# Addressing and issue of the indirect stores for the compacted edge table and the self-loop table

A Trainium2 kernel in Tile, reviewed for correctness before it was run.

## The reference

~~~python
import numpy as np
import jax
import jax.numpy as jnp
def _softmax(x, axis=-1):
    return jax.nn.softmax(x, axis=axis)
def _gelu(x):
    return jax.nn.gelu(x, approximate=True)
def _silu(x):
    return jax.nn.silu(x)
def _sigmoid(x):
    return jax.nn.sigmoid(x)
def _layernorm(x, axis=-1, eps=1e-05):
    m = jnp.mean(x, axis=axis, keepdims=True)
    v = jnp.var(x, axis=axis, keepdims=True)
    return (x - m) / jnp.sqrt(v + eps)
def _scatter_add(tgt, idx, src, axis=0):
    return tgt.at[idx].add(src)
def _segment_sum(src, seg, n):
    return jax.ops.segment_sum(src, seg, n)
kernel_name = 'mk_gnn_preln_d2_gnn_r8_c01074'
def setup_inputs(seed: int=0):
    np.random.seed(seed)
    _w = jnp.asarray
    def _rec_inputs():
        import jax
        import jax.numpy as jnp
        _gk = jax.random.key(seed)
        x = -0.0005121 + 1.001 * jax.random.normal(jax.random.fold_in(_gk, 1), (12500, 64), jnp.float32)
        _s = jax.random.randint(jax.random.fold_in(_gk, 2), (100000,), 0, 12500, jnp.int32)
        _d = jax.random.randint(jax.random.fold_in(_gk, 3), (100000,), 0, 12500, jnp.int32)
        _loop = jnp.arange(12500, dtype=jnp.int32)
        src = jnp.concatenate([_s, _d, _loop])
        dst = jnp.concatenate([_d, _s, _loop])
        _o = jnp.argsort(dst, stable=True)
        src = src[_o]
        dst = dst[_o]
        edge_attr_8 = 0.000398945 + 1.00003 * jax.random.normal(jax.random.fold_in(_gk, 12), (212500, 8), jnp.float32)
        edge_type_16 = jax.random.randint(jax.random.fold_in(_gk, 14), (212500,), 0, 16, jnp.int32)
        return (x, src, dst, edge_attr_8, edge_type_16)
    x, src, dst, edge_attr_8, edge_type_16 = _rec_inputs()
    def _L0_gnn_setup():
        import jax, jax.numpy as jnp
        import numpy as np
        N_NODES = 6250
        N_EDGES = 100000
        D_IN = 64
        D_OUT = 64
        NUM_RELS = 16
        key = jax.random.key(seed)
        k1, k2, k3, k4, k5 = jax.random.split(key, 5)
        feat = jax.random.normal(k1, (N_NODES, D_IN), dtype=jnp.float32)
        weight = jax.random.normal(k2, (NUM_RELS, D_IN, D_OUT), dtype=jnp.float32) * 0.05
        src = jax.random.randint(k3, (N_EDGES,), 0, N_NODES, dtype=jnp.int32)
        dst = jax.random.randint(k4, (N_EDGES,), 0, N_NODES, dtype=jnp.int32)
        etypes = jax.random.randint(k5, (N_EDGES,), 0, NUM_RELS, dtype=jnp.int32)
        return {'feat': feat, 'weight': weight, 'src': src, 'dst': dst, 'etypes': etypes}
    _L0_gnn_all = _L0_gnn_setup()
    _L0_gnn_in = {k: v for k, v in _L0_gnn_all.items() if k in ('weight',)}
    del _L0_gnn_all
    def _L1_gnn_setup():
        import jax, jax.numpy as jnp
        import numpy as np
        N_NODES = 6250
        E_EDGES = 100000
        IN_F = 64
        OUT_F = 64
        EDGE_F = 8
        key = jax.random.key(seed)
        ks = jax.random.split(key, 6)
        x = jax.random.normal(ks[0], (N_NODES, IN_F), dtype=jnp.float32)
        edge_index = jax.random.randint(ks[1], (2, E_EDGES), 0, N_NODES, dtype=jnp.int64)
        edge_attr = jax.random.normal(ks[2], (E_EDGES, EDGE_F), dtype=jnp.float32)
        fan_in1 = 2 * IN_F + EDGE_F
        W1 = jax.random.normal(ks[3], (fan_in1, OUT_F), dtype=jnp.float32) / np.sqrt(fan_in1)
        b1 = jnp.zeros((OUT_F,), dtype=jnp.float32)
        W2 = jax.random.normal(ks[4], (OUT_F, OUT_F), dtype=jnp.float32) / np.sqrt(OUT_F)
        b2 = jnp.zeros((OUT_F,), dtype=jnp.float32)
        return {'x': x, 'edge_index': edge_index, 'edge_attr': edge_attr, 'W1': W1, 'b1': b1, 'W2': W2, 'b2': b2}
    _L1_gnn_all = _L1_gnn_setup()
    _L1_gnn_in = {k: v for k, v in _L1_gnn_all.items() if k in ('W1', 'b1', 'W2', 'b2')}
    del _L1_gnn_all
    return {'x': x, 'src': src, 'dst': dst, 'edge_attr_8': edge_attr_8, 'edge_type_16': edge_type_16, 'L0_gnn_weight': _L0_gnn_in['weight'], 'L1_gnn_W1': _L1_gnn_in['W1'], 'L1_gnn_b1': _L1_gnn_in['b1'], 'L1_gnn_W2': _L1_gnn_in['W2'], 'L1_gnn_b2': _L1_gnn_in['b2']}
def reference(x, src, dst, edge_attr_8, edge_type_16, L0_gnn_weight, L1_gnn_W1, L1_gnn_b1, L1_gnn_W2, L1_gnn_b2):
    import jax
    import jax.numpy as jnp
    def _L0_gnn_ref(feat, weight, src, dst, etypes):
        import jax, jax.numpy as jnp
        import numpy as np
        N_NODES = 6250
        N_EDGES = 100000
        D_IN = 64
        D_OUT = 64
        NUM_RELS = 16
        num_rels = weight.shape[0]
        h_src = feat[src]
        msg = jnp.zeros((h_src.shape[0], weight.shape[2]), dtype=feat.dtype)
        for r in range(num_rels):
            mask = etypes == r
            msg = msg + h_src * mask[:, None].astype(feat.dtype) @ weight[r]
        out = jax.ops.segment_sum(msg, dst, num_segments=feat.shape[0])
        return out
    def _L1_gnn_ref(x, edge_index, edge_attr, W1, b1, W2, b2):
        import jax, jax.numpy as jnp
        import numpy as np
        N_NODES = 6250
        E_EDGES = 100000
        IN_F = 64
        OUT_F = 64
        EDGE_F = 8
        src, dst = (edge_index[0], edge_index[1])
        msg_input = jnp.concatenate([x[src], x[dst], edge_attr], axis=1)
        h = jax.nn.relu(msg_input @ W1 + b1)
        msg = h @ W2 + b2
        out = jax.ops.segment_sum(msg, dst, num_segments=x.shape[0])
        return out
    edge_index = jnp.stack([src, dst])
    h = jnp.maximum(_layernorm(x, axis=-1), 0.0)
    x = x + _L0_gnn_ref(h, L0_gnn_weight, src, dst, edge_type_16)
    h = jnp.maximum(_layernorm(x, axis=-1), 0.0)
    x = x + _L1_gnn_ref(h, edge_index, edge_attr_8, L1_gnn_W1, L1_gnn_b1, L1_gnn_W2, L1_gnn_b2)
    return x
_drawn_inputs = setup_inputs
def setup_inputs(seed=0):
    import zlib
    import numpy as np
    out = dict(_drawn_inputs(seed))
    spreads = {'L1_gnn_b1': (0.0, 0.1), 'L1_gnn_b2': (0.0, 0.1)}
    factors = {}
    for name, (base, spread) in spreads.items():
        noise = np.random.default_rng([zlib.crc32(name.encode()), seed]).standard_normal(out[name].shape)
        drawn = base * np.exp(spread * noise) if base else spread * noise
        out[name] = jnp.asarray(drawn.astype(out[name].dtype))
    for name, factor in factors.items():
        out[name] = (out[name] * factor).astype(out[name].dtype)
    return out
~~~

## The kernel before

This version passed the check below.

Parts that the change does not touch are left out, as marked.

~~~python
from contextlib import ExitStack, contextmanager
import numpy as np
import concourse.bacc as bacc
import concourse.bass as bass
import concourse.tile as tile
from concourse import mybir
from concourse._compat import with_exitstack
from concourse.bass_utils import run_bass_kernel_spmd
from concourse.masks import make_identity, make_upper_triangular
F32 = mybir.dt.float32
BF16 = mybir.dt.bfloat16
I32 = mybir.dt.int32
AF = mybir.ActivationFunctionType
ALU = mybir.AluOpType
AX = mybir.AxisListType
ENG = mybir.EngineType
PSUM = bass.MemoryType.PSUM
DRAM = bass.MemoryType.DRAM
P = 128
N = 12500
D = 64
R = 16
EA = 8
E = 212500
EPS = 1e-5
NB = -(-N // P)
LB = 14
assert NB % LB == 0
XB = LB
FRONT = (6, 14, 14, 14, 14, 14, 12, 6, 4)
assert sum(FRONT) == NB
NJ = NB
NT = 1664
EP = NT * P
PAD_DST = N
DA = D + 1
G = 4
W = 40
WT = 12
RW = R * WT
RH = R // 2
HW = RH * WT
AHEAD = 128
AHEAD2 = AHEAD + 28
NGR = NT // G
NTR = -(-E // P)
NTC = -(-(E - N) // P)
NGC = -(-NTC // G)
ROW = 208
WIN = 224
CL = 202
PARTS = EP // (P * ROW)
RAWG = 8
RAWT = RAWG * G
RAWE = RAWT * P
CUT = 28
SHIFT = RAWG - CUT // G
NG1 = NGC + SHIFT
UPTO = [0, 188, 384, 580, 776, 972, 1168, 1364, 2 * -(-NTC // 2)]
PMAX = max(b - a for a, b in zip(UPTO, UPTO[1:]))
EC = EP - N + P * 8 // 5 + 7
LROW = 416
LWIN = 672
LN = 32
LPARTS = EP // (P * LROW)
LOOPS_UPTO = [0, 2560, 5632, 8704, NB * P]
SRC = 1 << 14
MOVE = 1 << 19
L1_PE, L1_ADD = (2, 1), (5, 2)
L2_Z, L2_HID, L2_PE, L2_ADD = (3, 1), (4, 1), (6, 1), (9, 1)
BEGIN = 8
# ... lines 72 to 77 left out
NW = NB * P + W
BS = 2
GS2 = 17
SLACK = 2
SN = BS * P
NFIN = NB // BS + 1
BLOCKS = [(BS * k, BS) for k in range(NFIN - 2)] + [(NB - 2, 1), (NB - 1, 1)]
NREG = NFIN - 3
FIN = [-(-GS2 * (k + 1) // 2) + SLACK - 1 for k in range(NREG)] + [408, 412, NGR - 1]
STEP = [sum(f < g for f in FIN) for g in range(NGR)]
# ... lines 88 to 109 left out
LEAST, MOST = bounds()
WE = W + EA
EARLY = 4
NBW = 6
RG = 8
RB = 4
NCH = 8
NG = NT // P
SB = 8
NS = -(-((EP + NB * (P - 1)) // P) // SB) * SB
NSB = NS // SB
CH = 17
assert NSB % CH == 0
JT = -(-NS // P)
REC = 4 + EA
def bc(ap, axis, n, shape):
    return ap.unsqueeze(axis).to_broadcast(shape)
@with_exitstack
def gnn_kernel(
    ctx: ExitStack, tc, x, src, dst, etype, attr, src_t, dst_t, attr_t, rows_c, rows_l, raw_c, raw_f, first, last, step_t, step_c, least, most, w_rel, w1, b1, w2, b2, out
):
    nc = tc.nc
    V, S, G_, T = nc.vector, nc.scalar, nc.gpsimd, nc.tensor
    keep = ctx.enter_context(tc.tile_pool(name="keep", bufs=1))
    dram = ctx.enter_context(tc.tile_pool(name="dram", bufs=1, space=DRAM))
    h_rows = dram.tile([NB * P, D], F32, name="h_rows")
    a_rows = dram.tile([NB * P, D], F32, name="a_rows")
    a_early = dram.tile([NB * P, D], F32, name="a_early")
    b_rows = dram.tile([NW, D], F32, name="b_rows")
    dst_l = dram.tile([NGR, G * P], BF16, name="dst_l")
    edges_c = dram.tile([EC * 2, 1], I32, name="edges_c")
    t_loop = dram.tile([NB * P, 1], F32, name="t_loop")
    ident = keep.tile([P, P], F32, name="ident")
    make_identity(nc, ident)
    iota_n = keep.tile([P, P], F32, name="iota_n")
    G_.iota(iota_n, pattern=[[1, P]], base=0, channel_multiplier=0, allow_small_or_imprecise_dtypes=True)
    eps = keep.tile([P, 1], F32, name="eps")
    V.memset(eps, EPS)
    x_sb = keep.tile([P, NB * D], F32, name="x_sb")
# ... lines 149 to 156 left out
    flag = keep.tile([1, 1], I32, name="flag")
    NCK = 3 * PARTS + 4 * LPARTS + 4
    odds = keep.tile([P, NCK], F32, name="odds")
    V.memset(odds, 0.0)
    odds_of = iter([odds[:, k : k + 1] for k in range(NCK)])
    iota_s = keep.tile([P, RW], F32, name="iota_s")
    G_.iota(iota_s, pattern=[[1, RW]], base=0, channel_multiplier=0, allow_small_or_imprecise_dtypes=True)
    neg_w = keep.tile([W, 1], F32, name="neg_w")
    G_.iota(neg_w, pattern=[[0, 1]], base=0, channel_multiplier=-1, allow_small_or_imprecise_dtypes=True)
    def stats(pool, x_b, nb, name):
        st = pool.tile([P, nb, 6], F32, name=f"{name}_st")
        mv = pool.tile([P, nb, 2], F32, name=f"{name}_mv")
        rs = pool.tile([P, 2, nb], F32, name=f"{name}_rs")
# ... lines 170 to 176 left out
    def layer_norm(pool, b0, nb, name):
        shape = [P, nb, D]
        mv, rs = stats(pool, x3[:, b0 : b0 + nb, :], nb, name)
        h = pool.tile(shape, F32, name=f"{name}_h")
# ... lines 181 to 183 left out
    def load_front(pool):
        xf = pool.tile([P, NJ, D], F32, name="xf", bufs=1)
# ... lines 186 to 188 left out
        for k, nb in enumerate(FRONT):
            j0 = sum(FRONT[:k])
            for p0, p1 in ((0, P - 16), (P - 16, P - 1)):
# ... lines 192 to 194 left out
                )
        return xf
    def front(pool, xf):
        for k, nb in enumerate(FRONT):
# ... lines 199 to 201 left out
            off = pool.tile([P, nb], F32, name="r_off")
# ... lines 203 to 206 left out
            if on_s < nb:
                v = slice(on_s, nb)
                shape = [P, nb - on_s, D]
                V.tensor_tensor(x_b[:, v, :], x_b[:, v, :], bc(mv[:, v, 0], 2, D, shape), op=ALU.subtract)
                V.scalar_tensor_tensor(x_b[:, v, :], x_b[:, v, :], 0.0, bc(rs[:, v], 2, D, shape), op0=ALU.max, op1=ALU.mult)
            nc.sync.dma_start(h_rows.rearrange("(p j) c -> p j c", p=P)[:, j0 : j0 + nb, :], x_b)
            yield last
    def in_order():
        with ExitStack() as c2:
            own = c2.enter_context(tc.tile_pool(name="own", bufs=1))
            land = c2.enter_context(tc.tile_pool(name="land", bufs=14))
            c3 = c2.enter_context(ExitStack())
            prep = c3.enter_context(tc.tile_pool(name="prep", bufs=2))
# ... lines 220 to 226 left out
            class InOrder:
                def __init__(self, engine):
                    self.engine = engine
                def __getattr__(self, name):
                    def issue(*args, **kw):
                        with behind(self.engine):
                            last_ins[self.engine] = getattr(self.engine, name)(*args, **kw)
                        return last_ins[self.engine]
                    return issue
            V_, S_, T_, Q_, P_ = (InOrder(e) for e in (V, S, T, nc.sync, G_))
            def load_rows(c, Q):
                firsts = first_of(rows_c[c], Q)
                w = prep.tile([P, 3, WIN + 1], I32, name="c_in")
                Q.dma_start(w, rows_c[c])
                return w, firsts
            def first_of(rows, Q):
                d = prep.tile([P // 2, 2], I32, name="r_first")
                Q.dma_start(d, rows[:, 0, :1].rearrange("(h p) o -> p (h o)", h=2))
                return d
            c4 = c3.enter_context(ExitStack())
            fr = c4.enter_context(tc.tile_pool(name="front", bufs=2))
            raw = own.tile([P, 4, RAWT], I32, name="raw")
            nc.sync.dma_start(raw, raw_c)
            raw_rows = [own.tile([P, 2, G, D], F32, name=f"raw_rows{k}") for k in range(RAWG // 2)]
            raw_tiles = iter(range(RAWT))
            def gather_raw(n):
                for _, k in zip(range(n), raw_tiles):
                    g, i = divmod(k, G)
                    P_.indirect_dma_start(
                        out=raw_rows[g // 2][:, g % 2, i, :],
                        out_offset=None,
                        in_=x[:, :],
                        in_offset=bass.IndirectOffsetOnAxis(ap=raw[:, 3, k : k + 1], axis=0),
                    )
                return ()
            rows_0 = load_rows(0, nc.sync)
            xf = load_front(fr)
            tables = [own.tile([P, RH, SN + AHEAD], F32, name=f"table{k}") for k in range(2)]
            src_c = own.tile([P, UPTO[-1]], I32, name="src_c")
            rsel = own.tile([P, RH], F32, name="rsel")
            G_.iota(rsel, pattern=[[2, RH]], base=0, channel_multiplier=0, allow_small_or_imprecise_dtypes=True)
            V.tensor_single_scalar(rsel[D:], rsel[D:], 1.0, op=ALU.add)
            place_c = own.tile([P // 2, PARTS, 2], F32, name="place_c")
            G_.iota(
                place_c,
                pattern=[[P * ROW, PARTS], [ROW, 2]],
                base=0,
                channel_multiplier=2 * ROW,
                allow_small_or_imprecise_dtypes=True,
            )
            place_t = prep.tile([PMAX // 2, 2, P], F32, name="t_place", bufs=1)
            G_.iota(place_t, pattern=[[P, 2], [1, P]], base=0, channel_multiplier=2 * P, allow_small_or_imprecise_dtypes=True)
            none = own.tile([1, NB * P - N], F32, name="none")
            G_.memset(none, -1.0)
            wrel = own.tile([P, RH, D], F32, name="wrel")
            local = own.tile([P, NT], F32, name="local")
            sums = [own.tile([DA, SN + AHEAD2], F32, name=f"sums{k}") for k in range(2)]
            first_row = own.tile([1, NGR], I32, name="first_row")
            src_i = own.tile([P, NT], I32, name="src_i")
            place_row = own.tile([1, NGR], I32, name="place_row")
            w1ab = own.tile([P, 2, D], F32, name="w1ab")
            b1_bc = own.tile([P, D], F32, name="b1_bc")
            w2b = own.tile([DA, D], F32, name="w2b")
            b_win = [own.tile([WE, D], F32, name=f"b_win{k}") for k in range(NBW)]
            NHID = 6
            hid = [own.tile([P, G, DA], F32, name=f"hid{k}") for k in range(NHID)]
            for t in hid:
                G_.memset(t[:, :, D:], 1.0)
            ident_2 = own.tile([P, D], F32, name="ident_2")
            V_.tensor_tensor(ident_2, ident[:, :D], ident[:, D:], op=ALU.add)
            zero = own.tile([P, D], F32, name="zero")
            G_.memset(zero, 0.0)
            a_last = own.tile([P, 2, D], F32, name="a_last")
            last_n = own.tile([P, 2], F32, name="last_n")
            G_.iota(last_n, pattern=[[P, 2]], base=(NB - 2) * P, channel_multiplier=1, allow_small_or_imprecise_dtypes=True)
            def weights():
                for k in range(2):
# ... lines 304 to 326 left out
            def local_targets():
                n = NGR // RB
                d = prep.tile([n, RB, G * P], I32, name="local_d", bufs=1)
                f = prep.tile([n, RB], I32, name="local_f", bufs=1)
                o = prep.tile([n, RB, G * P], BF16, name="local_o", bufs=1)
# ... lines 332 to 334 left out
                for g in range(RB):
                    V_.tensor_tensor(o[:, g, :], d[:, g, :], f[:, g : g + 1].to_broadcast([n, G * P]), op=ALU.subtract)
                    yield
                Q_.dma_start(dst_l.rearrange("(n g) e -> n g e", n=n), o)
                Q_.dma_start(src_i, src_t)
                for t in sums:
                    V_.memset(t, 0.0)
                V_.tensor_scalar(first_row, first_row, 0.0, float(N), op0=ALU.max, op1=ALU.min)
                V_.tensor_tensor(place_row, first_row, place_row, op=ALU.subtract)
                yield
                V_.tensor_scalar(place_row, place_row, 0.0, float(SN + AHEAD2 - W), op0=ALU.max, op1=ALU.min)
                yield
            def sources_of_last(of, pool):
                for g in of:
                    s_bc = pool.tile([P, G * P], I32, name="s_bc", bufs=1)
                    Q_.dma_start(s_bc, src[g * G * P : (g + 1) * G * P].unsqueeze(0).to_broadcast([P, G * P]))
                    yield from rest(8)
                    for k in range(2):
                        V_.tensor_scalar(of_last[g][k], s_bc, last_n[:, k : k + 1], None, op0=ALU.is_equal)
                        yield
            of_last = []
            def locals_of(c):
                n = NT // NCH
                cs = slice(c * n, (c + 1) * n)
                d = prep.tile([P, n], I32, name="local_e", bufs=1)
                f = prep.tile([P, n // G], I32, name="local_w", bufs=1)
# ... lines 361 to 363 left out
                V_.tensor_tensor(
                    local[:, cs].rearrange("p (g k) -> p g k", k=G),
                    d.rearrange("p (g k) -> p g k", k=G),
                    bc(f, 2, G, [P, n // G, G]),
                    op=ALU.subtract,
                )
                yield
            def compact(c, rows, V, rest):
                d0 = prep.tile([P, 1], F32, name="c_d0")
                few = prep.tile([P, 1], F32, name="c_few")
                rows, firsts = rows
                at = prep.tile([P // 2, 2], F32, name="c_at")
                to = prep.tile([P // 2, 2], I32, name="c_to")
                f = prep.tile([P, 3, WIN + 1], F32, name="c_f", bufs=1)
                v = prep.tile([P, WIN], I32, name="c_v", bufs=1)
                move = prep.tile([P, WIN], I32, name="c_move", bufs=1)
                w = prep.tile([P, CL, 2], I32, name="c_out")
                dst_w, src_w, typ_w = rows[:, 0, :], rows[:, 1, :WIN], rows[:, 2, :WIN]
                past, m, word = f[:, 0, :], f[:, 1, :WIN], f[:, 2, :WIN]
                V.tensor_copy(d0, dst_w[:, :1])
                V.tensor_scalar(past, dst_w, d0, None, op0=ALU.subtract)
                yield
                V.tensor_tensor(m, past[:, 1:], past[:, :WIN], op=ALU.is_equal)
                V.tensor_tensor(m, m, past[:, :WIN], op=ALU.mult)
                yield
                V.tensor_scalar(word, typ_w, 1.0, 0.0, op0=ALU.add, op1=ALU.max)
                V.tensor_scalar(word, word, float(R + 1), float(SRC), op0=ALU.min, op1=ALU.mult)
                yield
                V.tensor_tensor(word, word, src_w, op=ALU.add)
                V.scalar_tensor_tensor(v, m, float(MOVE), word, op0=ALU.mult, op1=ALU.add)
                yield
                V.tensor_single_scalar(next(odds_of), past[:, WIN - 1 : WIN], float(WIN - 1 - CL), op=ALU.is_gt)
                V.tensor_single_scalar(few, past[:, ROW : ROW + 1], float(ROW - CL), op=ALU.is_lt)
                V.scalar_tensor_tensor(
                    next(odds_of), dst_w[:, ROW : ROW + 1], float(N), few, op0=ALU.is_lt, op1=ALU.mult
                )
                V.tensor_tensor(at, place_c[:, c, :], firsts, op=ALU.subtract)
                V.tensor_scalar(at, at, 0.0, float(EC - CL), op0=ALU.max, op1=ALU.min)
                V.tensor_single_scalar(to, at, 2.0, op=ALU.mult)
                yield
                for k in range(5):
# ... lines 405 to 410 left out
                yield
                V.tensor_scalar(w[:, :, 1], move[:, :CL], d0, None, op0=ALU.add)
                yield from rest(8)
                yield from store(edges_c, to, w.rearrange("p c k -> p (c k)"), rest)
            def store(table, to, rows, rest, pause=16):
                for half in range(2):
                    P_.indirect_dma_start(
                        out=table[:, :],
                        out_offset=bass.IndirectOffsetOnAxis(ap=to[:, half : half + 1], axis=0),
                        in_=rows[half * P // 2 : (half + 1) * P // 2],
                        in_offset=None,
                    )
                    yield from rest(pause)
            raw_code = own.tile([P, RAWT], F32, name="raw_code")
            raw_places = own.tile([1, RAWT], I32, name="raw_places")
            def codes_raw():
                f = prep.tile([P, RAWT], I32, name="raw_f", bufs=1)
                row = prep.tile([1, RAWT], I32, name="raw_r", bufs=1)
                even = prep.tile([P, RAWT], I32, name="raw_e", bufs=1)
                rel = prep.tile([P, RAWT], I32, name="raw_t", bufs=1)
                d = prep.tile([P, RAWT], F32, name="raw_d", bufs=1)
                ok = prep.tile([P, RAWT], F32, name="raw_ok", bufs=1)
                bad = prep.tile([P, RAWT], F32, name="raw_bad", bufs=1)
                Q_.dma_start(f, raw_f.unsqueeze(0).to_broadcast([P, RAWT]))
                Q_.dma_start(row, raw_f.unsqueeze(0))
                dst_r, next_r, typ_r = raw[:, 0], raw[:, 1], raw[:, 2]
                V_.tensor_scalar(rel, typ_r, 1.0, 0.0, op0=ALU.add, op1=ALU.max)
                V_.tensor_single_scalar(rel, rel, float(R + 1), op=ALU.min)
                V_.tensor_single_scalar(even, rel, 1, op=ALU.bitwise_and)
                yield
# ... lines 441 to 443 left out
                yield
                V_.tensor_tensor(d, dst_r, f, op=ALU.subtract)
                V_.scalar_tensor_tensor(bad, d, float(WT), d, op0=ALU.is_ge, op1=ALU.mult, accum_out=next(odds_of))
                V_.scalar_tensor_tensor(d, rel, float(WT // 2), d, op0=ALU.mult, op1=ALU.add)
# ... lines 448 to 451 left out
                yield
                V_.tensor_scalar(raw_places, row, 0.0, float(SN + AHEAD - WT), op0=ALU.max, op1=ALU.min)
                yield
            def rows_raw(k):
                n = 2 * G
                r = raw_rows[k].rearrange("p a g d -> p (a g) d")
                st = prep.tile([P, n, 6], F32, name="raw_st")
                mv = prep.tile([P, n, 2], F32, name="raw_mv")
                rs = prep.tile([P, 3, n], F32, name="raw_rs")
# ... lines 461 to 471 left out
            def load_loops(q):
                w = prep.tile([P, 3, LWIN + 1], I32, name="l_in", bufs=1)
                Q_.dma_start(w, rows_l[q])
                return w, first_of(rows_l[q], Q_)
            def loops(q, rows, pauses=(8, 16)):
                d0 = prep.tile([P, 1], F32, name="l_d0")
                few = prep.tile([P, 1], F32, name="l_few")
                rows, firsts = rows
                to = prep.tile([P // 2, 2], I32, name="l_to")
                f = prep.tile([P, 4, LWIN + 1], F32, name="l_f", bufs=1)
                top = prep.tile([P, LN], F32, name="l_top")
                top_i = prep.tile([P, LN], I32, name="l_top_i")
                dst_w, src_w, typ_w = rows[:, 0, :], rows[:, 1, :LWIN], rows[:, 2, :LWIN]
                past, ends, key, typ = f[:, 0, :], f[:, 1, :LWIN], f[:, 2, :LWIN], f[:, 3, :LWIN]
                V_.tensor_copy(d0, dst_w[:, :1])
                V_.tensor_scalar(past, dst_w, d0, None, op0=ALU.subtract)
                yield
                V_.tensor_tensor(ends, past[:, 1:], past[:, :LWIN], op=ALU.subtract)
                yield
                V_.tensor_scalar(typ, typ_w, 1.0, 0.0, op0=ALU.add, op1=ALU.max)
                yield
                V_.tensor_scalar(key, past[:, :LWIN], -32.0, 32.0 * 64, op0=ALU.mult, op1=ALU.add)
                yield
                V_.scalar_tensor_tensor(key, typ, float(R + 1), key, op0=ALU.min, op1=ALU.add)
                yield
                V_.scalar_tensor_tensor(key, ends, 1.0, key, op0=ALU.is_equal, op1=ALU.mult)
# ... lines 498 to 507 left out
                )
                V_.tensor_single_scalar(next(odds_of), past[:, LROW : LROW + 1], float(LN), op=ALU.is_gt)
                V_.tensor_single_scalar(few, past[:, LWIN:], float(LN), op=ALU.is_lt)
                V_.scalar_tensor_tensor(next(odds_of), dst_w[:, LWIN:], float(N), few, op0=ALU.is_lt, op1=ALU.mult)
                V_.tensor_scalar(to, firsts, 0.0, float(NB * P - LN), op0=ALU.max, op1=ALU.min)
                yield
                for k in range(0, LN, 8):
                    V_.max(out=top[:, k : k + 8], in_=key)
                    yield
                    if k + 8 < LN:
                        V_.match_replace(out=key, in_to_replace=top[:, k : k + 8], in_values=key, imm_value=0.0)
                        yield
                V_.tensor_copy(top_i, top)
                V_.tensor_single_scalar(top_i, top_i, 31, op=ALU.bitwise_and)
                V_.tensor_scalar(top, top_i, -1.0, None, op0=ALU.add)
                yield from rest(pauses[0])
                yield from store(t_loop, to, top, rest, pauses[1])
                stored.append(q)
                yield
            stored = []
            def load_tiles(c, Q):
                b0, b1 = UPTO[c], UPTO[c + 1]
                n = b1 - b0
                q = prep.tile([PMAX // 2, 2, P, 2], I32, name="t_in")
                row = prep.tile([1, 2, PMAX], I32, name="t_row", bufs=1)
# ... lines 533 to 535 left out
                Q.dma_start(row[:, 1, :n], step_c[b0:b1].unsqueeze(0))
                return q, row
            def codes(c, q, row, psA, V, S, T, rest):
                b0, nt = UPTO[c], UPTO[c + 1] - UPTO[c]
                n = nt // 2
                i_ = prep.tile([PMAX // 2, 3, 2, P], I32, name="t_i", bufs=1)
                f = prep.tile([PMAX // 2, 3, 2, P], F32, name="t_f", bufs=1)
                most = prep.tile([PMAX // 2, 1], F32, name="t_most")
                code = prep.tile([P, PMAX], F32, name="code")
                places = prep.tile([1, PMAX], I32, name="places")
# ... lines 546 to 554 left out
                yield
                V.tensor_single_scalar(sf, low, float(N - 1), op=ALU.min)
                V.tensor_single_scalar(even, rel, 1, op=ALU.bitwise_and)
                yield
                V.tensor_tensor(d, q[:n, :, :, 1], bc(first_d, 2, P, [n, 2, P]), op=ALU.subtract)
                V.tensor_tensor(most[:n], d[:, 0, P - 1 :], d[:, 1, P - 1 :], op=ALU.max)
                V.tensor_single_scalar(next(odds_of)[:n], most[:n], float(WT), op=ALU.is_ge)
                yield
# ... lines 563 to 579 left out
                turned = psA.tile([P, 2, 2, PMAX // 2], F32, name="hT", bufs=1)
# ... lines 581 to 594 left out
            def gather(table, idx, g, last):
                t = land.tile([P, G, D], F32, name="rows")
# ... lines 597 to 606 left out
            def relations(code, k, n):
                off = wk.tile([P, G, RW], BF16, name="off_r")
                oh = wk.tile([P, G, RW], F32, name="oh_r", bufs=L1_PE[0] + 2)
# ... lines 610 to 626 left out
            def finish(k, psA):
# ... lines 628 to 632 left out
                turned = psA.tile([P, BS * P + BS * D], F32, name="pT", bufs=1)
# ... lines 634 to 647 left out
                both = wk.tile([P, BS * P], F32, name="both", bufs=1)
# ... lines 649 to 655 left out
                st = wk.tile([P, nb, 6], F32, name="s_st")
                mv = wk.tile([P, nb, 2], F32, name="s_mv")
                rs = wk.tile([P, 2, nb], F32, name="s_rs")
                h = wk.tile([P, nb, D], F32, name="s_h")
# ... lines 660 to 670 left out
                hT_p = psA.tile([P, P], F32, name="pab", bufs=2)
# ... lines 672 to 674 left out
                hT = wk.tile([P, P], F32, name="hT")
                S_.copy(hT[:rows, :], hT_p[:rows, :])
                yield from rest(2)
                ab = wk.tile([P, 2, BS, D], F32, name="ab")
                pabs = []
                for i in range(nb):
                    pab = psA.tile([P, 2, D], F32, name="pab", bufs=2)
# ... lines 682 to 703 left out
            def some(t, at, b0, n, psA):
# ... lines 705 to 708 left out
                h = prep.tile([P, BS, D], F32, name="b_h", bufs=3)
                rel = prep.tile([P, BS * P], F32, name="b_rel", bufs=3)
# ... lines 711 to 714 left out
                turned = psA.tile([P, BS * P], F32, name="hT", bufs=1)
# ... lines 716 to 737 left out
            def verdict(psA):
                span = prep.tile([NGR // G, 2, G], I32, name="v_span", bufs=1)
                bad = prep.tile([NGR // G, G], F32, name="v_bad", bufs=1)
                lim = prep.tile([1, 2, 2, max(len(LEAST), len(MOST))], I32, name="v_lim", bufs=1)
                bad_l = prep.tile([1, max(len(LEAST), len(MOST))], F32, name="v_bad_l", bufs=1)
                count = prep.tile([P, 1], F32, name="v_count", bufs=1)
                one = prep.tile([P, 1], F32, name="v_one", bufs=1)
# ... lines 745 to 763 left out
                all_p = psA.tile([1, 1], F32, name="pab", bufs=2)
# ... lines 765 to 798 left out
            def first_layer(psA, loops_0):
# ... lines 800 to 837 left out
                for it in range(NG1 - RAWG + L1_ADD[1]):
# ... lines 839 to 869 left out
                    for g in now:
                        pa_of[g] = psA.tile([P, G, HW], F32, name="pa", bufs=4)
# ... lines 872 to 898 left out
            def results(k, ps):
                (b0, nb), t = BLOCKS[k], sums[k % 2]
                po = ps.tile([P, BS, D], F32, name="po", bufs=1)
# ... lines 902 to 905 left out
                o = wk2.tile([P, BS, D], F32, name="o", bufs=3)
# ... lines 907 to 918 left out
            def second_layer(ps):
                iota_p = ps.tile([P, W], F32, name="iota_p", bufs=1)
# ... lines 921 to 925 left out
                for it in range(NGR + L2_ADD[1]):
                    g = it
                    if g < NGR:
                        if g % RG == 0:
                            at_b.update(enumerate(windows(first_row, g, PAD_DST, Q_), g))
                        if g % RB == 0:
                            local_bc = wk2.tile([W, RB * G * P], BF16, name="local_bc", bufs=3)
# ... lines 933 to 936 left out
                            of_edges = wk2.tile([WE, RB * G * P], F32, name="of_edges", bufs=3)
# ... lines 938 to 940 left out
                        if n:
                            bw = b_win[g % NBW]
                            Q_.dma_start(bw[:W, :], b_rows[bass.ds(at_b.pop(g), W), :])
                            if g == 1:
                                for _ in range(2, EARLY):
                                    t = wk2.tile([P, 2, G * P], F32, name="of_last", bufs=EARLY - 2)
# ... lines 947 to 949 left out
                            if g % 2 == 0:
                                cols = slice(g % RB * G * P, (g % RB + 2) * G * P)
                                off = wk2.tile([W, 2 * G * P], BF16, name="off")
                                S_.activation(off, local_bc[:, cols], AF.Abs, bias=neg_w)
                                S_.activation(of_edges[:W, cols], off, AF.Relu, bias=1.0, scale=-1.0)
                                pz = ps.tile([P, 2, G, D], F32, name="pz", bufs=4)
# ... lines 956 to 968 left out
                    for g in of_z.get(it, []):
                        n = n_of[g]
                        if n:
                            hid_of[g] = wk2.tile([P, G, D], F32, name="z", bufs=3)
                            V_.tensor_tensor(hid_of[g][:, :n, :], pz_of.pop(g)[:, :n, :], a_of.pop(g)[:, :n, :], op=ALU.add)
                    for g in of_hid.get(it, []):
                        n = n_of[g]
                        if n:
# ... lines 977 to 979 left out
                            oh_of[g] = wk2.tile([P, G, W], F32, name="oh", bufs=5)
# ... lines 981 to 986 left out
                    for g in of_pe.get(it, []):
                        n = n_of[g]
                        if n:
                            if g % 4 == 0:
                                pa = ps.tile([DA, 4, W], F32, name="pa", bufs=2)
# ... lines 992 to 1012 left out
            with tc.tile_pool(name="own_ps1", bufs=1, space=PSUM) as psA:
# ... lines 1014 to 1032 left out
                wk = c3.enter_context(tc.tile_pool(name="first_wk", bufs=2))
                first_layer(psA, loops_0)
            c3.close()
            wk2 = c2.enter_context(tc.tile_pool(name="second_wk", bufs=2))
            last_ins.clear()
            with tc.tile_pool(name="own_ps2", bufs=1, space=PSUM) as psB:
                second_layer(psB)
    def in_any_order():
        for b0 in range(0, NB, XB):
            load_x(b0, nc.sync)
        with ExitStack() as c0:
            rel_rows = dram.tile([NB * P, R * D], F32, name="rel_rows")
            rel_table = rel_rows.rearrange("n (r d) -> (n r) d", r=R)
            recs = dram.tile([P * NS, REC], I32, name="recs")
            blk_dram = dram.tile([2, P * JT], I32, name="blk_dram")
            recs_by_part = recs.rearrange("(p j) w -> p (j w)", p=P)
            early = c0.enter_context(tc.tile_pool(name="early", bufs=1))
            blk_row = early.tile([1, 2, P * JT], I32, name="blk_row")
            with ExitStack() as c1:
                big = c1.enter_context(tc.tile_pool(name="p1big", bufs=1))
                wk = c1.enter_context(tc.tile_pool(name="p1wk", bufs=2))
                ps1 = c1.enter_context(tc.tile_pool(name="p1ps1", bufs=1, space=PSUM))
                ps2 = c1.enter_context(tc.tile_pool(name="p1ps2", bufs=2, space=PSUM))
                upper = big.tile([P, P], BF16, name="upper")
                make_upper_triangular(nc, upper, val=1.0, diag=False)
                ones = big.tile([P, P], BF16, name="ones")
                V.memset(ones, 1.0)
                pick = big.tile([P, 2 * P - 1], BF16, name="pick")
                V.memset(pick, 0.0)
                V.memset(pick[:, P - 1 : P], 1.0)
                iota_b = big.tile([P, NB], BF16, name="iota_b")
                G_.iota(iota_b, pattern=[[1, NB]], base=0, channel_multiplier=0, allow_small_or_imprecise_dtypes=True)
                wrel = big.tile([D, R, D], F32, name="wrel")
                nc.scalar.dma_start(wrel, w_rel.rearrange("r i o -> i r o"))
                dst_i = big.tile([P, NT], I32, name="dst_i")
                src_i = big.tile([P, NT], I32, name="src_i")
                typ_i = big.tile([P, NT], I32, name="typ_i")
# ... lines 1070 to 1072 left out
                tmp_i = big.tile([P, NT], I32, name="tmp_i")
                hi = big.tile([P, NT], BF16, name="hi")
                lo = big.tile([P, NT], F32, name="lo")
# ... lines 1076 to 1079 left out
                ok = big.tile([P, NT], F32, name="ok")
                typ_f = big.tile([P, NT], F32, name="typ_f")
                row_f = big.tile([P, NT], F32, name="row_f")
# ... lines 1083 to 1089 left out
                fill = big.tile([P, NS // SB, REC], I32, name="fill")
# ... lines 1091 to 1095 left out
                OB = 16
                def one_hot(t0):
                    oh = wk.tile([P, OB, NB], BF16, name="oh", bufs=3)
# ... lines 1099 to 1105 left out
                cnt = big.tile([P, NG, NB], BF16, name="cnt")
                for g in range(NG):
                    pc = ps1.tile([P, NB], F32, name="pc")
# ... lines 1109 to 1113 left out
                pt = ps1.tile([P, NB], F32, name="pc")
                for g in range(NG):
                    T.matmul(pt, lhsT=ones, rhs=cnt[:, g, :], start=(g == 0), stop=(g == NG - 1))
                tot = big.tile([P, 4, NB], F32, name="tot")
                tot_i = big.tile([P, NB], I32, name="tot_i")
# ... lines 1119 to 1126 left out
                jt = big.tile([P, JT], F32, name="jt")
                G_.iota(jt, pattern=[[1, JT]], base=0, channel_multiplier=JT, allow_small_or_imprecise_dtypes=True)
                ends = big.tile([P, JT, NB], F32, name="ends")
                V.tensor_tensor(ends, bc(jt, 2, NB, [P, JT, NB]), bc(tot[:, 2, :], 1, JT, [P, JT, NB]), op=ALU.is_ge)
                blk = big.tile([P, JT], F32, name="blk")
                V.tensor_reduce(blk, ends, axis=AX.X, op=ALU.add)
                blk_i = big.tile([P, 2, JT], I32, name="blk_i")
# ... lines 1134 to 1137 left out
                offs = big.tile([P, NG, NB], F32, name="offs")
                for g in range(NG):
                    po = ps1.tile([P, NB], F32, name="pc")
# ... lines 1141 to 1144 left out
                LB = 14
                hs = {}
                def relation_products(b):
# ... lines 1148 to 1150 left out
                    hT_p = ps1.tile([D, P], F32, name="hT_p")
                    T.transpose(hT_p, h[:, b % LB, :], ident)
                    hT = wk.tile([D, P], F32, name="hT")
                    S.copy(hT, hT_p)
                    pr = ps1.tile([P, R * D], F32, name="pr")
# ... lines 1156 to 1164 left out
                    rows = wk.tile([P, R * D], F32, name="rows", bufs=3)
# ... lines 1166 to 1168 left out
                CB = 13
                n_batches = NT // OB
                for q in range(n_batches):
                    t0 = q * OB
                    if q % CB == 0:
                        cs = slice(t0, t0 + CB * OB)
                        at = wk.tile([P, CB * OB, EA], F32, name="at")
                        nc.scalar.dma_start(at, attr.rearrange("(p j) w -> p j w", p=P)[:, cs, :])
                        rec = wk.tile([P, CB * OB, REC], I32, name="rec")
# ... lines 1178 to 1183 left out
                    slot = wk.tile([P, OB], F32, name="slot")
                    for half in range(2):
                        pp = ps2.tile([P, 2, 512], F32, name="pp")
# ... lines 1187 to 1204 left out
                        sel = wk.tile([P, 2, 4 * NB], F32, name="sel")
# ... lines 1206 to 1217 left out
                    si = wk.tile([P, 4, OB], I32, name="si", bufs=4)
# ... lines 1219 to 1234 left out
            def load_records(pool, c):
                t = pool.tile([P, CH * SB, REC], I32, name="rc")
# ... lines 1237 to 1239 left out
            def targets(pool, rc, j0):
                oh = pool.tile([P, SB, P], F32, name="ohn", bufs=2)
# ... lines 1242 to 1248 left out
            def gather(pool, table, rc, j0, col):
                t = pool.tile([P, SB, D], F32, name="rows_of", bufs=4)
# ... lines 1251 to 1268 left out
            with ExitStack() as c2:
                wk = c2.enter_context(tc.tile_pool(name="p2wk", bufs=2))
                ps = c2.enter_context(tc.tile_pool(name="p2ps", bufs=3, space=PSUM))
                for sb in range(NSB):
# ... lines 1273 to 1277 left out
                    pa = ps.tile([P, SB, D], F32, name="pa")
# ... lines 1279 to 1284 left out
            late = c0.enter_context(tc.tile_pool(name="late", bufs=1))
            b_sb = late.tile([P, NB * D], F32, name="b_sb")
            agg = late.tile([P, NB * DA], F32, name="agg")
            V.memset(agg, 0.0)
            w1ab = late.tile([D, 2, D], F32, name="w1ab")
            nc.scalar.dma_start(w1ab, w1[: 2 * D].rearrange("(k i) o -> i k o", k=2))
            w1c = late.tile([SB * EA, SB, D], F32, name="w1c")
# ... lines 1292 to 1294 left out
            b1_bc = late.tile([P, D], F32, name="b1_bc")
            nc.scalar.dma_start(b1_bc, b1.unsqueeze(0).to_broadcast([P, D]))
            w2b = late.tile([DA, D], F32, name="w2b")
            nc.scalar.dma_start(w2b[:D, :], w2)
            nc.scalar.dma_start(w2b[D:DA, :], b2.unsqueeze(0))
            with ExitStack() as c3:
                wk = c3.enter_context(tc.tile_pool(name="p3wk", bufs=2))
                ps = c3.enter_context(tc.tile_pool(name="p3ps", bufs=2, space=PSUM))
                LB = 14
                for b0 in range(0, NB, LB):
                    h = layer_norm(wk, b0, LB, "s")
                    a_st = wk.tile([P, LB, D], F32, name="a_st")
                    for b in range(0, LB, 2):
                        hT_p = ps.tile([D, 2, P], F32, name="hT_p")
                        for k in range(2):
                            T.transpose(hT_p[:, k, :], h[:, b + k, :], ident)
                        hT = wk.tile([D, 2, P], F32, name="hT")
                        S.copy(hT, hT_p)
                        pab = ps.tile([P, 2, 2, D], F32, name="pab")
# ... lines 1314 to 1329 left out
            with ExitStack() as c4:
                wk = c4.enter_context(tc.tile_pool(name="p4wk", bufs=2))
                ps1 = c4.enter_context(tc.tile_pool(name="p4ps1", bufs=1, space=PSUM))
                ps = c4.enter_context(tc.tile_pool(name="p4ps", bufs=2, space=PSUM))
                hid = [wk.tile([P, SB, DA], F32, name=f"hid{k}", bufs=1) for k in range(3)]
                for t in hid:
                    V.memset(t, 1.0)
                for sb in range(NSB):
# ... lines 1338 to 1342 left out
                    atT_p = ps1.tile([SB * EA, P], F32, name="atT_p")
                    at8 = wk.tile([P, SB, EA], F32, name="at8")
                    S.copy(at8, rc[:, j0 : j0 + SB, 4:].bitcast(F32))
                    T.transpose(atT_p, at8.rearrange("p j w -> p (j w)"), ident)
                    atT = wk.tile([SB * EA, P], F32, name="atT")
                    S.copy(atT, atT_p)
                    ohT = wk.tile([P, SB, P], F32, name="ohT")
                    for q in range(2):
                        ohT_p = ps.tile([P, 4, P], F32, name="ohT_p")
# ... lines 1352 to 1355 left out
                    pz = ps1.tile([P, SB, D], F32, name="pz")
# ... lines 1357 to 1359 left out
                    z = wk.tile([P, SB, D], F32, name="z")
# ... lines 1361 to 1364 left out
                    for q in range(2):
                        pg = ps.tile([P, 4, DA], F32, name="pg")
# ... lines 1367 to 1371 left out
            with ExitStack() as c5:
                wk = c5.enter_context(tc.tile_pool(name="p5wk", bufs=3))
                ps = c5.enter_context(tc.tile_pool(name="p5ps", bufs=2, space=PSUM))
                LB = 7
                for b0 in range(0, NB, LB):
                    po = ps.tile([P, LB, D], F32, name="po")
                    for b in range(LB):
                        at = (b0 + b) * DA
                        gT_p = ps.tile([DA, P], F32, name="gT_p")
                        T.transpose(gT_p, agg[:, at : at + DA], ident)
                        gT = wk.tile([DA, P], F32, name="gT")
                        S.copy(gT, gT_p)
                        T.matmul(po[:, b, :], lhsT=gT, rhs=w2b, start=True, stop=True)
                    o = wk.tile([P, LB, D], F32, name="o")
# ... lines 1386 to 1396 left out
def kernel(x, src, dst, edge_attr_8, edge_type_16, L0_gnn_weight, L1_gnn_W1, L1_gnn_b1, L1_gnn_W2, L1_gnn_b2):
# ... lines 1398 to 1405 left out
    src_p, typ_p, attr_p = padded(src, 0, len(dst_p)), padded(edge_type_16, -1, len(dst_p)), padded(edge_attr_8, 0)
    def rows(parts, row, width):
        order = np.arange(parts * P).reshape(parts, P // 2, 2).transpose(0, 2, 1).reshape(-1)
        at = order[:, None] * row + np.arange(width + 1)
# ... lines 1410 to 1447 left out
    aps = {
        name: nc.dram_tensor(f"in_{name}", a.shape, mybir.dt.from_np(a.dtype), kind="ExternalInput").ap()
        for name, a in arrays.items()
    }
    out = nc.dram_tensor("out_0", (N, D), F32, kind="ExternalOutput").ap()
# ... lines 1453 to 1457 left out
~~~

## The change

Each part of the compacted edge list and of the self-loop types goes to DRAM with one 128-row indirect store instead of two 64-row stores. The row offsets come straight from `d0`, the first target already held per partition, with `place_c` laid out as one value per partition in the even-then-odd row order of the host arrays. This removes the small `first_of` loads, halves the number of Pool-issued scatters, and drops one pause per part.

~~~diff
--- before.py
+++ after.py
@@ -234,16 +234,11 @@
                         return last_ins[self.engine]
                     return issue
             V_, S_, T_, Q_, P_ = (InOrder(e) for e in (V, S, T, nc.sync, G_))
             def load_rows(c, Q):
-                firsts = first_of(rows_c[c], Q)
                 w = prep.tile([P, 3, WIN + 1], I32, name="c_in")
                 Q.dma_start(w, rows_c[c])
-                return w, firsts
-            def first_of(rows, Q):
-                d = prep.tile([P // 2, 2], I32, name="r_first")
-                Q.dma_start(d, rows[:, 0, :1].rearrange("(h p) o -> p (h o)", h=2))
-                return d
+                return w
             c4 = c3.enter_context(ExitStack())
             fr = c4.enter_context(tc.tile_pool(name="front", bufs=2))
             raw = own.tile([P, 4, RAWT], I32, name="raw")
             nc.sync.dma_start(raw, raw_c)
@@ -265,16 +260,17 @@
             src_c = own.tile([P, UPTO[-1]], I32, name="src_c")
             rsel = own.tile([P, RH], F32, name="rsel")
             G_.iota(rsel, pattern=[[2, RH]], base=0, channel_multiplier=0, allow_small_or_imprecise_dtypes=True)
             V.tensor_single_scalar(rsel[D:], rsel[D:], 1.0, op=ALU.add)
-            place_c = own.tile([P // 2, PARTS, 2], F32, name="place_c")
-            G_.iota(
-                place_c,
-                pattern=[[P * ROW, PARTS], [ROW, 2]],
-                base=0,
-                channel_multiplier=2 * ROW,
-                allow_small_or_imprecise_dtypes=True,
-            )
+            place_c = own.tile([P, PARTS], F32, name="place_c")
+            for h in range(2):
+                G_.iota(
+                    place_c[h * D :][:D],
+                    pattern=[[P * ROW, PARTS]],
+                    base=h * ROW,
+                    channel_multiplier=2 * ROW,
+                    allow_small_or_imprecise_dtypes=True,
+                )
             place_t = prep.tile([PMAX // 2, 2, P], F32, name="t_place", bufs=1)
             G_.iota(place_t, pattern=[[P, 2], [1, P]], base=0, channel_multiplier=2 * P, allow_small_or_imprecise_dtypes=True)
             none = own.tile([1, NB * P - N], F32, name="none")
             G_.memset(none, -1.0)
@@ -370,11 +366,10 @@
                 yield
             def compact(c, rows, V, rest):
                 d0 = prep.tile([P, 1], F32, name="c_d0")
                 few = prep.tile([P, 1], F32, name="c_few")
-                rows, firsts = rows
-                at = prep.tile([P // 2, 2], F32, name="c_at")
-                to = prep.tile([P // 2, 2], I32, name="c_to")
+                at = prep.tile([P, 1], F32, name="c_at")
+                to = prep.tile([P, 1], I32, name="c_to")
                 f = prep.tile([P, 3, WIN + 1], F32, name="c_f", bufs=1)
                 v = prep.tile([P, WIN], I32, name="c_v", bufs=1)
                 move = prep.tile([P, WIN], I32, name="c_move", bufs=1)
                 w = prep.tile([P, CL, 2], I32, name="c_out")
@@ -396,9 +391,9 @@
                 V.tensor_single_scalar(few, past[:, ROW : ROW + 1], float(ROW - CL), op=ALU.is_lt)
                 V.scalar_tensor_tensor(
                     next(odds_of), dst_w[:, ROW : ROW + 1], float(N), few, op0=ALU.is_lt, op1=ALU.mult
                 )
-                V.tensor_tensor(at, place_c[:, c, :], firsts, op=ALU.subtract)
+                V.tensor_tensor(at, place_c[:, c : c + 1], d0, op=ALU.subtract)
                 V.tensor_scalar(at, at, 0.0, float(EC - CL), op0=ALU.max, op1=ALU.min)
                 V.tensor_single_scalar(to, at, 2.0, op=ALU.mult)
                 yield
                 for k in range(5):
@@ -412,16 +407,15 @@
                 V.tensor_scalar(w[:, :, 1], move[:, :CL], d0, None, op0=ALU.add)
                 yield from rest(8)
                 yield from store(edges_c, to, w.rearrange("p c k -> p (c k)"), rest)
             def store(table, to, rows, rest, pause=16):
-                for half in range(2):
-                    P_.indirect_dma_start(
-                        out=table[:, :],
-                        out_offset=bass.IndirectOffsetOnAxis(ap=to[:, half : half + 1], axis=0),
-                        in_=rows[half * P // 2 : (half + 1) * P // 2],
-                        in_offset=None,
-                    )
-                    yield from rest(pause)
+                P_.indirect_dma_start(
+                    out=table[:, :],
+                    out_offset=bass.IndirectOffsetOnAxis(ap=to, axis=0),
+                    in_=rows,
+                    in_offset=None,
+                )
+                yield from rest(pause)
             raw_code = own.tile([P, RAWT], F32, name="raw_code")
             raw_places = own.tile([1, RAWT], I32, name="raw_places")
             def codes_raw():
                 f = prep.tile([P, RAWT], I32, name="raw_f", bufs=1)
@@ -471,14 +465,13 @@
                 yield
             def load_loops(q):
                 w = prep.tile([P, 3, LWIN + 1], I32, name="l_in", bufs=1)
                 Q_.dma_start(w, rows_l[q])
-                return w, first_of(rows_l[q], Q_)
+                return w
             def loops(q, rows, pauses=(8, 16)):
                 d0 = prep.tile([P, 1], F32, name="l_d0")
                 few = prep.tile([P, 1], F32, name="l_few")
-                rows, firsts = rows
-                to = prep.tile([P // 2, 2], I32, name="l_to")
+                to = prep.tile([P, 1], I32, name="l_to")
                 f = prep.tile([P, 4, LWIN + 1], F32, name="l_f", bufs=1)
                 top = prep.tile([P, LN], F32, name="l_top")
                 top_i = prep.tile([P, LN], I32, name="l_top_i")
                 dst_w, src_w, typ_w = rows[:, 0, :], rows[:, 1, :LWIN], rows[:, 2, :LWIN]
@@ -508,9 +501,9 @@
                 )
                 V_.tensor_single_scalar(next(odds_of), past[:, LROW : LROW + 1], float(LN), op=ALU.is_gt)
                 V_.tensor_single_scalar(few, past[:, LWIN:], float(LN), op=ALU.is_lt)
                 V_.scalar_tensor_tensor(next(odds_of), dst_w[:, LWIN:], float(N), few, op0=ALU.is_lt, op1=ALU.mult)
-                V_.tensor_scalar(to, firsts, 0.0, float(NB * P - LN), op0=ALU.max, op1=ALU.min)
+                V_.tensor_scalar(to, d0, 0.0, float(NB * P - LN), op0=ALU.max, op1=ALU.min)
                 yield
                 for k in range(0, LN, 8):
                     V_.max(out=top[:, k : k + 8], in_=key)
                     yield
~~~

## The check

The check is the build for the chip, then a run in the instruction-level simulator with its race detector on. The run must end, and the outputs must be finite and agree with the reference within bounds. The ways it can end:

A. it passes
B. a data race: two accesses to the same memory (SBUF, PSUM or DRAM) that nothing orders, a PSUM bank conflict among them
C. a semaphore race: a wait that different increments can meet, or an increment or clear that is not ordered with a wait and can change what the wait sees
D. deadlock or hang: instructions wait on each other for ever, whether the build finds the cycle, the simulator stops, or the run times out
E. NaN or inf turns up in an output or on the way
F. wrong values: finite, but they differ from the reference by more than the check allows
G. a read of memory that was never written or still holds another tile's data, or an access out of bounds
H. the build refuses the kernel: no space, an operand or instruction that the hardware rules do not allow, or a check of the builder such as low-precision accumulation
I. the chip stops the program with an error

## The review, before the run

**Addresses.** The host order is `np.arange(parts * P).reshape(parts, P // 2, 2).transpose(0, 2, 1)`, so partition 64h+q holds row 128c+2q+h. The two iotas use base `h * ROW`, channel step `2 * ROW` and part step `P * ROW`. That gives (128c+2q+h)·208, which matches, provided the iota counts channels from the operand's own first partition. Starting at partition 64 with 64 lanes is an ordinary operand. `d0` is the f32 copy of `dst_w[:, :1]`, the value `first_of` used to fetch. Doubled offsets stay near 401,000, exact in fp32.

**Bounds.** PARTS is 212992/(128·208) = 8. EC is 212992−12500+204+7 = 200703, so the clamp is 200501. The last offset in words is 401002, and 401002+404 = 401406 = 2·EC. The last padded rows start at 200076 and 200284, below the clamp and distinct. For `t_loop` the clamp is 12544−32 = 12512, and 12512+32 fits.

**Shapes and space.** `to` is [128,1], `w` is [128,404] and `top` is [128,32], so one index serves one row. Whole tiles are passed as operands elsewhere. `place_c` shrinks and `r_first` disappears, so space is no concern. No uninitialised read appears: both iotas together cover all 128 partitions of `place_c`.

**Order between instructions.** Each scatter names `table[:, :]`, so Tile orders successive scatters and later table reads. `to`, `w` and `top` are written by VectorE before the Pool DMA, and their slots are released after it. Dropping one `rest(pause)` only makes a part finish sooner. No manual semaphore is involved.

**Rows within one store: the place that deserves least trust.** Row r writes `CL` = 202 entries from r·208 − d0(r). The next row starts 208 minus the number of targets passed, about 12 at 17 edges per target, so about 196 entries later. Neighbouring rows therefore overlap by about six entries. This is required by design: the `few` test on `ROW - CL` flags a row whose successor would start beyond its end.

The loop table behaves the same way. 416/17 is about 24.5 targets per row, yet `LN` = 32 entries are written, so neighbours share seven or eight.

The old code split even and odd rows into two scatters. Two even rows start about 392 entries apart against 202 written, or about 49 against 32 in the loop table, so no scatter overlapped itself. Tile's wait ordered the even scatter before the odd one. After the change, partitions q and 64+q are neighbours inside one `P_.indirect_dma_start`, and they write the same DRAM words. So do 64+q and q+1.

The Trainium skill's DMA page (DMA: Bandwidth & Descriptors) says no semaphore wait can fall between two writes of one DMA. It asks that each destination element be named once, or that several DMAs be used with a wait between them. It also says nothing orders the 16 engines against each other. The overlapping writes here have no order.

**Values in the overlap.** They should agree. A tail entry and the neighbour's head entry are the same edge after compaction, with the same word and the same target (`move + d0`). Loop types agree too, and padding past N gives −1 in both. `past[:, WIN - 1 : WIN]` guards against a window with too few entries. Wrong numbers are therefore unlikely in any order of landing. What remains is whether the race detector compares writes inside one DMA. If it treats a DMA as a single access, the version passes. The careful even/odd split, pointless for equal data otherwise, suggests that such writes are objected to.

Chances: A 34%, B 54%, C 1%, D 2%, E 1%, F 4%, G 1%, H 3%, I 0%.

Forecast: B

## The result

The version failed with a data race.

~~~text
RaceCondition: Single-core race (core 0)
WRITE(edges_c_65) without proper synchronization with prior op WRITE(edges_c_65) that updates DMASW1_49 to 32, but this WRITE only waited on DMASW1_49 >= 16. Both are SDMA packets (numbered per (queue, engine) ring, over the whole run, in the order their producers registered them): prior is packet #9 on SWDGE queue 0 (qPoolDynamic) engine 0; current is packet #9 on SWDGE queue 0 (qPoolDynamic) engine 8: different SDMA engines of one queue, and nothing but a waited semaphore orders packets across engines. Remedy: wait the earlier DMA's semaphore before issuing the later one, or keep every packe [cut]
Prior Instruction I-317 :  PL DMACopy wait:S[DVE_49]>=44 out=[dt.int32@edges_c_65_set:[[1, 401406], [1, 1]]] in=[dt.int32@c_out_287_set:[[404, 128], [1, 404]], dt.int32@c_to_283_set:[[1, 128], [1, 1]], R[Pool_last_index_315]] queue=qPoolDynamic mode=Copy oob_is_err=True cce_op=AluOpType.bypass single_packet=False ant_dge_precooked=False  update:S[DMASW1_49]+=16
Current Instruction I-317 :  PL DMACopy wait:S[DVE_49]>=44 out=[dt.int32@edges_c_65_set:[[1, 401406], [1, 1]]] in=[dt.int32@c_out_287_set:[[404, 128], [1, 404]], dt.int32@c_to_283_set:[[1, 128], [1, 1]], R[Pool_last_index_315]] queue=qPoolDynamic mode=Copy oob_is_err=True cce_op=AluOpType.bypass single_packet=False ant_dge_precooked=False  update:S[DMASW1_49]+=16
~~~

## Why

The cause is that `store` now issues one scatter whose rows overlap in DRAM: a single `P_.indirect_dma_start` with `ap=to` and `in_=rows`.

**Overlap in `edges_c`.** By `np.arange(parts * P).reshape(parts, P // 2, 2).transpose(0, 2, 1)`, partition q holds row 2q of a part and partition 64+q holds row 2q+1. A row starts at entry r·208 − `d0` and writes `CL` = 202 entries. If the next row's first target is Δ higher, that row starts 208 − Δ entries later, so the two share 202 − (208 − Δ) = Δ − 6 entries.

The average is 212500/12500 = 17 edges per target. That makes Δ about 12, and the overlap about 6 entries, or 12 int32 words. The code demands this: `few` flags a row with Δ below `ROW - CL` = 6 while targets below `N` remain, because such a row would leave a gap.

**What the tool saw.** Prior and current are the same instruction, I-317, writing `edges_c_65` from a 128-row source (`[[404, 128], [1, 404]]`). The two packets lie on engines 0 and 8. The only wait printed on the instruction is `S[DVE_49]>=44`. The update of `DMASW1_49` to 32 is the DMA's own completion, which none of its packets can wait for.

Engines 0 and 8 fit rows q and 64+q. Split in row order over 16 engines, 128 rows put rows 0–7 on engine 0 and rows 64–71 on engine 8; the swizzle that the skill's DMA page gives for a 128-partition transfer puts rows 0–3 and 32–35 on engine 0 and rows 64–67 and 96–99 on engine 8. The tool names no partitions and the split of this scatter is not shown, so this last match is inferred.

**Why the version before passed.** Its `for half in range(2)` sent the even rows in one DMA and the odd rows in another. Two even rows start about 416 − 24.5 = 391 entries apart against 202 written, so no DMA overlapped itself. Both DMAs name `table[:, :]`, so Tile made the second wait for the first. That version also speaks against the reading that the checker objects to any scatter spread over engines: its 64-row scatters named the same whole table, though how they were spread over engines is not shown.

**Self-loops.** `loops` uses the same `store`. A row of 416 edges advances about 24.5 targets and writes `LN` = 32, so neighbours share about 7 or 8. The same fault is there by arithmetic; the printed report covers only `edges_c`.

**Repair.** None is shown. The repair with a run behind it is the form before: the two-pass `store`, with `to` as `[P // 2, 2]`, `first_of`, and the old `place_c`.

In the old code both halves' offsets sat on partitions 0–63. That form orders the overlapping writes rather than hiding them.

The iotas for `place_c`, the use of `d0` in place of `firsts`, and the dropped loads do not cause the race. They change where offsets come from and should leave their values alone; no run confirms those values.

**Not settled.** The evidence does not show whether overlapping entries carry equal data, because the lines that compute `move` are left out. It also does not show which pair of rows was reported first.

## On a chip

The Trainium skill's page "DMA: Bandwidth & Descriptors" says that one DMA with overlapping rows in an HBM destination can keep parts of the earlier row's data, varying from run to run, so the order of these writes is undefined on a chip too. In the shared words a wrong value would need two writers that hold different data; the code seems meant to write the same edge or loop type from both rows, in which case those words should come out the same in either order, but no run shown settles that.

## The review in hindsight

The review forecast the right letter for the right cause. The deciding step was to work out which rows each scatter holds: "After the change, partitions q and 64+q are neighbours inside one `P_.indirect_dma_start`, and they write the same DRAM words." It backed this with 202 entries written against about 196 between neighbours, and with 392 between the old code's even rows.

Its remaining doubt was whether the detector compares writes inside one DMA, and the tool answered that: both sides of the report are I-317. The old even/odd split was fair evidence and was read as such.

One statement goes further than the printed code: that a tail entry and the neighbour's head entry hold "the same word and the same target (`move + d0`)". The lines that build `move` are left out, so this could only be an expectation. It bore on the low chance given to F, not on the argument for B.

## What to carry to other kernels

When several scatters are merged into one, compute the destination range of every row and check that no two rows of the same DMA touch the same words. An order that existed between two DMAs is gone once their rows share one. Tile's dependencies hold between instructions, and the detector compares packets on different engines within a single instruction. Equal data in the overlap may keep the numbers right, but it does not order the writes.
